# A change to a kernel

A Trainium2 kernel in raw Bass. Each change is traced through the code before it is run; then its result is given, and at the end why.

## The inputs

From the reference program:

~~~python
kernel_name = 'mk_macaron_d1_jaxref_r4_a535d3'
~~~

The reference program's inputs, by name, type and shape:

~~~text
L0_attn_x: float32 [1, 4096, 256]
L0_attn_WQ: float32 [16, 16, 256]
L0_attn_WK: float32 [16, 16, 256]
L0_attn_WV: float32 [16, 16, 256]
L0_attn_WO: float32 [16, 256, 16]
L0_ffn_W_exp: float32 [256, 1024]
L0_ffn_b_exp: float32 [1024]
L0_ffn_up_weights: float32 [10, 512, 2, 2]
L0_ffn_up_bias: float32 [1024]
L0_ffn_down_weights: float32 [10, 512, 2, 2]
L0_ffn_W_con: float32 [1024, 256]
L0_ffn_b_con: float32 [256]
L0_ffn_down_bias: float32 [256]
~~~

## The kernel

This version passes the check below. Parts that the changes do not touch are left out, as marked.

~~~python
import concourse.bass as bass
from concourse import mybir
from contextlib import ExitStack
f32 = mybir.dt.float32
bf16 = mybir.dt.bfloat16
ALU = mybir.AluOpType
ACT = mybir.ActivationFunctionType
AX = mybir.AxisListType
S, D, H, DH = 4096, 256, 16, 16
HID, STAGES = 1024, 10
P = 128
TILE = 512
NT = S // TILE
NB = S // P
BT = TILE // P
DK = D // P
HB = HID // P
INNER = 7
DV = DH + 1
PARTS = 3
GROUPS = 6
SC = GROUPS * DH
SM = SC + PARTS
EPS = 1e-5
CH = [(j, c) for j in range(NT - 1, -1, -1) for c in range(j, -1, -1)]
NCH = len(CH)
LAST = {j: max(n for n, (a, _) in enumerate(CH) if a == j) for j in range(NT)}
NMX = NCH * BT
MX0 = [[(CH.index((j, c)), qs) for c in range(j, -1, -1) for qs in range(BT)] for j in range(NT)]
MX0_START = [sum(len(m) for m in MX0[:j]) for j in range(NT)]
H_AHEAD = 6
MX0_ALL = [i for m in MX0 for i in m]
MX0_FIRST = (BT - 1) * BT
SLICE = 6 * 16
LAG = 2
SB_AT, SA_AT = 2, 28
TB_AT, TA_AT = 4, 30
Q32 = 32
def w_offset(s):
    return 32 * (2 ** s - 1)
MX0_ALONE = MX0_START[NT - 2] + MX0_FIRST
W_LEN = w_offset(INNER)
INNER_DMAS = sum(min(HB, P // 2 ** (s + 1)) for s in range(INNER))
def program(nc, x, w_exp_t, up_w, up_b, down_w, w_con, b_con, down_b, wq, wk, wv, wo, out):
    ctx = ExitStack()
    with ctx:
        def sb(name, shape, dt=f32):
            return ctx.enter_context(nc.sbuf_tensor(name, shape, dt))
        def sem(name):
            return ctx.enter_context(nc.semaphore(name))
        X = sb("X", [P, NB, D])
        OA = sb("OA", [P, NB, D])
        V = sb("V", [P, NB, H, DV])
        QK = sb("QK", [P, 4 * S // 2])
        PG = sb("PG", [P, HB, TILE])
        PB = [[PG[:, 4 * i + 2 * k:4 * i + 2 * k + 2, :] for k in range(2)] for i in range(2)]
        SEL = sb("SEL", [P, Q32])
        VH = sb("VH", [P, NB, DV])
        MU = sb("MU", [P, DK, HID])
        MD = sb("MD", [P, HB, D])
        WQ, WK, WV, WO = (sb(n, [P, DK, D]) for n in ("WQ", "WK", "WV", "WO"))
        XN = sb("XN", [P, BT, D])
        XT = sb("XT", [P, DK, TILE])
        G = PG
        SP3 = [sb(f"SP{i}", [P, PARTS, TILE], bf16) for i in range(2)]
        REST = [sb(f"REST{i}", [P, TILE]) for i in range(2)]
        XN2A, XT2A = (OA[:, 4 * i:4 * i + 4, :] for i in range(2))
        OTS = XT[:, 0, :]
        OS = XN[:, 0, 0:P]
        MASK = sb("MASK", [P, TILE + 3 * P], bf16)
        ident = sb("ident", [P, P])
# ... lines 72 to 74 left out
        DU = sb("DU", [P, 3, 4, 4])
        DD = sb("DD", [P, 3, 4, 4])
        UB = sb("UB", [P, HB])
        GB = sb("GB", [P, HB])
        OB = sb("OB", [P, D])
        OB2 = REST[0][:, 0:D]
        BNS = sb("BNS", [P, NB, 6])
        LN = sb("LN", [P, 4, NB])
        MEAN = sb("MEAN", [P, NB])
        RSTD = sb("RSTD", [P, NB])
        MXP = sb("MXP", [P, NB, NT])
        NEGM = sb("NEGM", [P, 3, NB // 2])
        MP = sb("MP", [P, 2, PARTS, NB // 2], bf16)
        MROW = [sb(f"MROW{i}", [PARTS * NB // 2, P], bf16) for i in range(2)]
        RC = sb("RC", [P, BT])
        PS = ctx.enter_context(nc.psum_tensor("PS", [P, 8 * 512], f32))
        def bank(b, n=512):
            return PS[:, b * 512:b * 512 + n]
        def y_bank(b):
            return bank(6 + b % 2, D)
        TURNS = []
# ... lines 96 to 98 left out
        def turn_bank(kind, i):
            return 2 + TURNS.index((kind, i)) % 3
        def before_in_bank(kind, i):
            n = TURNS.index((kind, i))
            return TURNS[n - 3] if n >= 3 else None
        def qk(i):
            return QK[:, i * (S // 2):(i + 1) * (S // 2)].bitcast(bf16)
# ... lines 106 to 108 left out
        CK, CQ, NK, NQ = (qk(i) for i in range(4))
        oa = OA[:, :, :].rearrange("p a b -> p (a b)")
        vv = V[:, :, :, :].rearrange("p a b c -> p (a b c)")
        g_ = G[:, :, :].rearrange("p a b -> p (a b)")
        def fold_scratch(t):
            o = W_LEN
            return dict(w=t[:, 0:o], a=[t[:, o:o + 1024], t[:, o + 1024:o + 2048]],
                        xa=t[:, o + 2048:o + 2560], xb=t[:, o + 2560:o + 3072], t=t[:, o + 3072:o + 4096])
        FU, FD = fold_scratch(oa), fold_scratch(vv)
        BW = D + 1
        WE = g_[:, 0:HB * BW].rearrange("p (b d) -> p b d", b=HB)
        WC = [t[:, :, :].rearrange("p a b -> p (a b)") for t in (XN, XT)]
        T0 = QK[:, 0:HB * BW].rearrange("p (b d) -> p b d", b=HB)
        T1 = QK[:, HB * BW:2 * HB * BW].rearrange("p (b d) -> p b d", b=HB)
        TT = QK[:, 2 * HB * BW:3 * HB * BW].rearrange("p (b d) -> p b d", b=HB)
        AT = g_[:, 2560:2560 + 1024]
        def wc_block(b):
            return WC[b // 4][:, (b % 4) * D:(b % 4 + 1) * D]
        scratch = {n: nc.dram_tensor(f"{n}_parts", [PARTS, H * DH, S], bf16).ap() for n in "qk"}
        const_rdy, beta_rdy, dve_seq, pool_seq = sem("const_rdy"), sem("beta_rdy"), sem("dve_seq"), sem("pool_seq")
        in_up, in_down, in_we, in_wc, in_d, in_proj, in_bias = (
            sem(n) for n in ("in_up", "in_down", "in_we", "in_wc", "in_d", "in_proj", "in_bias"))
        x_in = [sem(f"x_in{t}") for t in range(NT)]
        a_up, a_down = sem("a_up"), sem("a_down")
        fold_ps, fold_ev, mix_a, mix_v, mu_ps, mu_ev = (
            sem(n) for n in ("fold_ps", "fold_ev", "mix_a", "mix_v", "mu_ps", "mu_ev"))
        at_ps, at_ev, md_ps, md_ev, gb_rdy, ob_rdy = (
            sem(n) for n in ("at_ps", "at_ev", "md_ps", "md_ev", "gb_rdy", "ob_rdy"))
        bns_done, ln_step, var_rdy, std_rdy = sem("bns_done"), sem("ln_step"), sem("var_rdy"), sem("std_rdy")
        xn_rdy, tr_ps, xt_rdy, xb_rdy = sem("xn_rdy"), sem("tr_ps"), sem("xt_rdy"), sem("xb_rdy")
# ... lines 139 to 157 left out
        FREE_Y, FREE_H, FREE_QK, FREE_REST, FREE_V, FREE_MX, FREE_O, FREE_PB = 2, 4, 4, 2, 2, 2, 1, 2
        def seq_f(t):
            return 2 * t - 1 if t else 0
        def seq_p(t):
            return 2 * t + 2 if t < NT - 1 else 2 * NT - 1
        def seq_w(t):
            return 2 * NT + 2 * t
        def seq_f2(t):
            return 2 * NT + 2 * t + 1
        def y_w(t):
            return NT + 2 * t - 1
        def y_f2(t):
            return NT + 2 * t + 2
        Y_W0, Y_LAST = NT, 3 * NT - 1
        def mx0_beside(t):
            late = [(t - 2, i) for i in range(MX0_FIRST, len(MX0[t - 2]))] if t >= 2 else []
            soon = [(t - 1, i) for i in range(min(MX0_FIRST, len(MX0[t - 1])))] if 1 <= t < NT else []
            return late, soon
        x_v = x.rearrange("(t b p) d -> t p b d", p=P, b=BT)
        out_v = out.rearrange("(t b p) d -> t p b d", p=P, b=BT)
        def tile_blocks(t):
            return bass.ds(t * BT, BT) if not isinstance(t, int) else slice(t * BT, (t + 1) * BT)
        def block_at(t, b):
            return bass.ds(t * BT + b, 1) if not isinstance(t, int) else slice(t * BT + b, t * BT + b + 1)
# ... lines 182 to 191 left out
                def over_o(t):
                    return t.rearrange("p (b c) -> p b c", b=HB).unsqueeze(2).to_broadcast([P, HB, 2, n])
# ... lines 194 to 199 left out
        A_FINAL = (INNER - 1) % 2
        def mix_steps(down):
            order = (9, 8, 7) if down else (7, 8, 9)
            wt = DD if down else DU
            for k, s in enumerate(order):
                t = 2 ** (s - INNER)
                for b in range(HB):
                    bit = (b // t) & 1
                    pb = (b // (2 * t)) * t + b % t
                    ia, ib = (bit, 2 + bit) if down else (2 * bit, 2 * bit + 1)
                    yield k, b, b & ~t, b | t, wt[:, s - INNER, pb, ia:ia + 1], wt[:, s - INNER, pb, ib:ib + 1]
        def mix_src(down, k, b):
            if k == 0 and down:
                return wc_block(b)
            w = D if down else BW
            return (T0, T1)[k % 2][:, b, 0:w]
        def mix_dst(down, k, b):
            w = D if down else BW
            return (T1, T0)[k % 2][:, b, 0:w]
        def slot(h, s):
            return (h, s) if s < NCH else (h + 1, s - NCH)
        def tiles_ending(n):
            return [j for j in range(NT) if LAST[j] == n]
        def chain(h, s):
            hh, n = (h, s - 2) if s >= 2 else (h - 1, s - 2 + NCH)
            return [(hh, j) for j in tiles_ending(n)]
        block = ctx.enter_context(nc.Block())
        @block.sync
        def _(sp):
            for i in range(2):
                sp.sem_inc(parts_out[i], 16)
            def inner_weights(src, dst, s, sig):
                n = 2 ** s
                hi = P // (2 * n)
                o = w_offset(s)
                d = dst[:, o:o + HB * n * 4].rearrange("p (b c) -> p b c", b=HB)
                w = src[s].rearrange("(b h c) e -> h b (c e)", b=HB, h=hi)
                if hi <= HB:
                    for k in range(hi):
                        sp.dma_start(d[2 * n * k:2 * n * (k + 1)], w[k:k + 1].to_broadcast([2 * n, HB, n * 4])
                                     ).then_inc(sig, 16)
                else:
                    for b in range(HB):
                        sp.dma_start(d[:, b, :], w[:, b, :].unsqueeze(1).to_broadcast([hi, 2 * n, n * 4])
                                     ).then_inc(sig, 16)
            for s in range(INNER):
                inner_weights(up_w, FU["w"], s, in_up)
            sp.dma_start(WE[:, :, :], w_exp_t.rearrange("(b p) d -> p b d", p=P)).then_inc(in_we, 16)
            for w, d in ((up_w, DU), (down_w, DD)):
                sp.dma_start(d[:, :, :, :], w[INNER:STAGES].rearrange("s (g p) e -> p s g e", p=P)).then_inc(in_d, 16)
            sp.dma_start(UB[:, :], up_b).then_inc(in_d, 16)
            sp.dma_start(OB[:, :], b_con.rearrange("(o d) -> o d", o=1).to_broadcast([P, D])).then_inc(in_bias, 16)
            sp.dma_start(OB2[:, :], down_b.rearrange("(o d) -> o d", o=1).to_broadcast([P, D])).then_inc(in_bias, 16)
            for t in range(NT):
                sp.dma_start(X[:, t * BT:(t + 1) * BT, :], x_v[t]).then_inc(x_in[t], 16)
            for s in range(INNER):
                inner_weights(down_w, FD["w"], s, in_down)
            for i in range(2):
                sp.dma_start(WC[i].rearrange("p (b d) -> p b d", d=D),
                             w_con[i * 512:(i + 1) * 512, :].rearrange("(b p) d -> p b d", p=P)).then_inc(in_wc, 16)
            for d, w in ((WQ, wq), (WK, wk), (WV, wv), (WO, wo)):
                sp.dma_start(d[:, :, :], w.rearrange("(k p) n -> p k n", p=P)).then_inc(in_proj, 16)
            def load_slice(kt, qt, h, j, sig):
                ts = slice(j * TILE, (j + 1) * TILE)
                hs = bass.ds(h * DH, DH) if not isinstance(h, int) else slice(h * DH, (h + 1) * DH)
                def part(name, p0, n, rep):
                    s = scratch[name][p0:p0 + n, hs, ts]
                    return s.to_broadcast([rep, DH, TILE]) if rep > 1 else s
                for dst, name, r0, p0, n, rep in (
                        (kt, "k", 0, 0, 3, 1), (kt, "k", 3, 0, 2, 1), (kt, "k", 5, 0, 1, 1),
                        (qt, "q", 0, 0, 1, 3), (qt, "q", 3, 1, 1, 2), (qt, "q", 5, 2, 1, 1)):
                    g = max(n, rep)
                    if dst is not None:
                        sp.dma_start(dst[r0 * DH:(r0 + g) * DH, ts], part(name, p0, n, rep)).then_inc(sig, 16)
# ... lines 274 to 285 left out
            def load_m(i, g):
                sp.wait_ge(mt_ev, i + 1)
                half = NB // 2
                c0 = (1 - g) * (S // 2)
                for p in range(PARTS):
                    sp.dma_start(CQ[SC + p:SC + p + 1, c0:c0 + S // 2], MROW[g][p * half:(p + 1) * half, :]
                                 ).then_inc(m_ld[g], 16)
# ... lines 293 to 326 left out
        def _(pool):
            seq = [0]
            def link(ins):
                seq[0] += 1
                ins.then_inc(pool_seq, 1)
                pool.wait_ge(pool_seq, seq[0])
            link(nc.gpsimd.memset(ident[:, :], 0.0))
            nc.gpsimd.affine_select(out=ident[:, :], in_=ident[:, :], compare_op=ALU.not_equal, fill=1.0, base=0,
                                    pattern=[[-1, P]], channel_multiplier=1).then_inc(const_rdy, 1)
            link(nc.gpsimd.memset(MASK[:, :], 0.0))
# ... lines 337 to 340 left out
            link(nc.gpsimd.tensor_tensor(SEL[:, :], SEL[:, :], ident[:, 2 * Q32:3 * Q32], ALU.add))
            nc.gpsimd.tensor_tensor(SEL[:, :], SEL[:, :], ident[:, 3 * Q32:4 * Q32], ALU.add).then_inc(const_rdy, 1)
            link(nc.gpsimd.memset(FD["a"][1][:, 0:HB], 1.0))
            pool.wait_ge(beta_rdy, 1)
# ... lines 345 to 347 left out
            def add_bias(t, n):
                pool.wait_ge(xn_rdy, n + 1)
                nc.gpsimd.tensor_tensor(X[:, tile_blocks(t), :], X[:, tile_blocks(t), :],
                                        OB[:, :].unsqueeze(1).to_broadcast([P, BT, D]), ALU.add).then_inc(xb_rdy, 1)
# ... lines 352 to 357 left out
            def copy_v(h, j, done):
                pool.wait_ge(pv_done, done + FREE_PB)
                pool.sem_inc(passed[0], 1)
                hs = slice(h, h + 1) if isinstance(h, int) else bass.ds(h, 1)
                nc.gpsimd.tensor_copy(VH[:, j * BT:(j + 1) * BT, :],
                                      V[:, j * BT:(j + 1) * BT, hs, :].rearrange("p b o v -> p b (o v)")
                                      ).then_inc(vh_rdy, 1)
# ... lines 365 to 391 left out
        def _(act):
# ... lines 393 to 399 left out
            def mix_a_side(down):
                for k, b, ia, ib, wa, wb in mix_steps(down):
                    if b == 0 and (k or down):
                        act.wait_ge(mix_v, HB * (k + 3 * down))
                    nc.scalar.activation(TT[:, b, 0:D if down else BW], mix_src(down, k, ia), ACT.Copy,
                                         scale=wa).then_inc(mix_a, 1)
            mix_a_side(0)
            for i in range(4):
                act.wait_ge(mu_ps, i + 1)
                nc.scalar.activation(MU[:, i // 2, (i % 2) * 512:(i % 2 + 1) * 512], bank(i), ACT.Copy
                                     ).then_inc(mu_ev, 1)
            act.wait_ge(in_wc, 32)
            mix_a_side(1)
            for i in range(2):
                act.wait_ge(at_ps, i + 1)
                nc.scalar.activation(AT[:, i * 512:(i + 1) * 512], bank(4 + i), ACT.Copy).then_inc(at_ev, 1)
            for i in range(4):
                act.wait_ge(md_ps, i + 1)
                nc.scalar.activation(MD[:, 2 * i:2 * i + 2, :].rearrange("p a b -> p (a b)"), bank(4 + i), ACT.Copy,
                                     scale=0.5).then_inc(md_ev, 1)
            def std(k, cols):
                act.wait_ge(var_rdy, k + 1)
                nc.scalar.activation(LN[:, 3, cols], LN[:, 2, cols], ACT.Sqrt).then_inc(std_rdy, 1)
            def gelus(n, y, blocks=range(HB)):
                act.wait_ge(y_ps, y * BT + 1)
                for b in blocks:
                    act.wait_ge(h_ps, n * HB + b + 1)
                    src = bank(turn_bank("h", n * HB + b) if isinstance(n, int) and n < NT else 2 + b % 4)
                    nc.scalar.activation(G[:, b, :], src, ACT.Gelu, bias=GB[:, b:b + 1]
                                         ).then_inc(gelu_done, 1)
            std(0, slice(0, NB))
            act.wait_ge(gb_rdy, 1)
            act.wait_ge(md_ev, 4)
            def high_parts(t):
                for w in range(4):
                    act.wait_ge(parts_out[w % 2], (t * 2 + w // 2) * 16 + 16)
                    act.wait_ge(qk_ps, t * 4 + w + 1)
                    nc.scalar.activation(SP3[w % 2][:, 0, :], bank(turn_bank("qk", t * 4 + w)), ACT.Copy).then_inc(hi_done, 1)
            def take_v(t):
                for b in range(BT):
                    act.wait_ge(v_ps, t * BT + b + 1)
                    nc.scalar.activation(V[:, t * BT + b, :, 0:DH],
                                         y_bank(b).rearrange("p (h v) -> p h v", v=DH), ACT.Copy
                                         ).then_inc(v_ev, 1)
            for t in range(NT + 1):
                if t:
                    std(t, slice(0, BT))
                if t < NT:
                    gelus(t, t, range(H_AHEAD))
                if t:
                    high_parts(t - 1)
                if t < NT:
                    gelus(t, t, range(H_AHEAD, HB))
# ... lines 453 to 456 left out
            def exps(h, n):
                j, c = CH[n]
                act.wait_ge(pv_done, h * NCH + n + 1)
                for half in range(2):
                    q0 = 2 * P if (j == c and half and j) else 0
                    act.wait_ge(st_ps[half], h * NCH + n + 1)
                    nc.scalar.activation(
                        PB[n % 2][half][:, :, q0:TILE],
                        PS[:, half * 1024:half * 1024 + 1024].rearrange("p (k q) -> p k q", k=2)[:, :, q0:TILE],
                        ACT.Exp, scale=1.0 / DH ** 0.5).then_inc(exp_done[half], 1)
            def take_sums(h, j):
                act.wait_ge(pv_done, h * NCH + LAST[j] + 1 + FREE_PB)
                act.wait_ge(os_ps, h * NT + (NT - 1 - j) + 1)
                nc.scalar.activation(OTS[:, :], bank(6), ACT.Copy).then_inc(ot_ev, 1)
            exps(0, 0)
            exps(0, 1)
            def turn(h, more):
                for s in range(LAG, NCH + LAG):
                    if s < NCH or more:
                        exps(*slot(h, s))
                    for j in tiles_ending(s - 1):
                        take_sums(h, j)
# ... lines 479 to 481 left out
            def o_rows(t):
                if not isinstance(t, int):
                    act.wait_ge(tr_ps, seq_w(t - 1) + 1)
                nc.scalar.activation(XN2B[:, :, :], OA[:, tile_blocks(t), :], ACT.Copy).then_inc(or_rdy, 1)
            act.wait_ge(o_ev, H * NT + FREE_O)
            o_rows(0)
            std(NT + 1, slice(0, BT))
            with act.Fori(0, NT - 1) as t:
                o_rows(t + 1)
                gelus(t + NT, y_f2(t) - 1)
                std(t + NT + 2, slice(0, BT))
            gelus(2 * NT - 1, Y_LAST)
        @block.vector
        def _(dve):
            seq = [0]
            def link(ins):
                seq[0] += 1
                ins.then_inc(dve_seq, 1)
                dve.wait_ge(dve_seq, seq[0])
# ... lines 501 to 513 left out
            link(last)
            nc.vector.tensor_scalar(nbeta[:, :], beta[:, :], -1.0, 1.0, ALU.mult, ALU.add).then_inc(beta_rdy, 1)
            dve.wait_ge(beta_rdy, 1)
            dve.wait_ge(in_up, 16 * INNER_DMAS)
            inner_product(nc.vector, FU, link)
            dve.sem_inc(a_up, 1)
            def stats(t, b):
                nc.vector.bn_stats(BNS[:, block_at(t, b), :].rearrange("p o s -> p (o s)"),
                                   X[:, block_at(t, b), :].rearrange("p o d -> p (o d)")).then_inc(bns_done, 1)
            for t in range(NT):
                dve.wait_ge(x_in[t], 16)
                for b in range(BT):
                    stats(t, b)
            def finish_stats(k, cols, w, done, before_std=()):
                def step(ins, n):
                    ins.then_inc(ln_step, 1)
                    dve.wait_ge(ln_step, 5 * k + n)
                L = [LN[:, i, 0:w] for i in range(4)]
                me, mo = BNS[:, cols, 1], BNS[:, cols, 4]
                ve, vo = BNS[:, cols, 2], BNS[:, cols, 5]
                dve.wait_ge(bns_done, done)
                nc.vector.tensor_tensor(L[0], me, mo, ALU.add)
                step(nc.vector.tensor_tensor(L[1], me, mo, ALU.subtract), 1)
                nc.vector.tensor_scalar(MEAN[:, cols], L[0], 0.5, None, ALU.mult)
                step(nc.vector.tensor_tensor(L[2], L[1], L[1], ALU.mult), 2)
                step(nc.vector.tensor_tensor(L[0], ve, vo, ALU.add), 3)
                step(nc.vector.tensor_scalar(L[1], L[0], 1.0 / D, EPS, ALU.mult, ALU.add), 4)
                nc.vector.scalar_tensor_tensor(L[2], L[2], 0.25, L[1], ALU.mult, ALU.add).then_inc(var_rdy, 1)
                for item in before_std:
                    maximum0(*item)
                dve.wait_ge(std_rdy, k + 1)
                step(nc.vector.reciprocal(RSTD[:, cols], L[3]), 5)
            def mix_v_side(down):
                for i, (k, b, ia, ib, wa, wb) in enumerate(mix_steps(down)):
                    if b == 0 and (k or down):
                        dve.wait_ge(mix_v, HB * (k + 3 * down))
                    dve.wait_ge(mix_a, HB * 3 * down + i + 1)
                    nc.vector.scalar_tensor_tensor(mix_dst(down, k, b), mix_src(down, k, ib), wb,
                                                   TT[:, b, 0:D if down else BW], ALU.mult, ALU.add
                                                   ).then_inc(mix_v, 1)
            dve.wait_ge(in_d, 48)
            dve.wait_ge(fold_ev, HB)
            mix_v_side(0)
            dve.wait_ge(mix_v, 3 * HB)
            nc.vector.tensor_tensor(GB[:, :], T1[:, :, D], UB[:, :], ALU.add).then_inc(gb_rdy, 1)
            dve.wait_ge(in_bias, 32)
            link(nc.vector.tensor_tensor(OB[:, :], OB[:, :], OB2[:, :], ALU.add))
            nc.vector.tensor_scalar(OB[:, :], OB[:, :], 0.5, None, ALU.mult).then_inc(ob_rdy, 1)
            dve.wait_ge(mu_ps, 4)
            dve.wait_ge(gb_rdy, 1)
            mix_v_side(1)
            finish_stats(0, slice(0, NB), NB, NB)
            def normalize(dst, t, before):
                if before is not None:
                    dve.wait_ge(tr_ps, before)
                for b in range(BT):
                    last = nc.vector.tensor_scalar(
                        dst[:, b, :], X[:, block_at(t, b), :].rearrange("p o d -> p (o d)"),
                        MEAN[:, block_at(t, b)], RSTD[:, block_at(t, b)], ALU.subtract, ALU.mult)
                last.then_inc(xn_rdy, 1)
            def take_transposed(dst, seq):
                dve.wait_ge(tr_ps, seq + 1)
                for k in range(DK):
                    last = nc.vector.tensor_copy(dst[:, k, :], bank(k))
                last.then_inc(xt_rdy, 1)
            def residual_block(t, y, b, beside=()):
                for item in beside:
                    maximum0(*item)
                dve.wait_ge(y_ps, y * BT + b + 2)
                xb = X[:, block_at(t, b), :].rearrange("p o d -> p (o d)")
                nc.vector.tensor_tensor(xb, y_bank(b), xb, ALU.add).then_inc(y_ev, 1)
            def residual_stats(t, y):
                for b in range(BT):
                    dve.wait_ge(y_ev, y * BT + b + 1 + FREE_Y)
                    stats(t, b)
            def rests(t):
                for w in range(4):
                    u = t * 4 + w
                    dve.wait_ge(hi_done, u + 1)
                    dve.wait_ge(parts_done, u + 1)
                    nc.vector.tensor_tensor(REST[w % 2][:, :], bank(turn_bank("qk", u)), SP3[w % 2][:, 0, :],
                                            ALU.subtract).then_inc(rest_done, 1)
                    dve.wait_ge(rest_done, u + 1 + FREE_QK)
                    nc.vector.tensor_copy(SP3[w % 2][:, 1, :], REST[w % 2][:, :]).then_inc(mid_done, 1)
                    dve.wait_ge(mid_done, u + 1)
                    nc.vector.tensor_tensor(SP3[w % 2][:, 2, :], REST[w % 2][:, :], SP3[w % 2][:, 1, :],
                                            ALU.subtract).then_inc(parts_done, 1)
            def maximum0(j, i):
                n, qs = MX0[j][i]
                maximum(MX0_START[j] + i, n, qs, 5)
            def maximum(seq, n, qs, b):
# ... lines 605 to 607 left out
                if j == c:
# ... lines 609 to 611 left out
                    nc.vector.tensor_tensor_reduce(out=s, in0=s, in1=MASK[:, 3 * P - qs * P:3 * P - qs * P + w],
                                                   scale=1.0, scalar=-3e38, op0=ALU.add, op1=ALU.max,
                                                   accum_out=dst).then_inc(mx_red, 1)
                else:
                    nc.vector.tensor_reduce(dst, bank(b), AX.X, ALU.max).then_inc(mx_red, 1)
            dve.wait_ge(at_ps, 2)
            nc.vector.memset(V[:, :, :, DH:DV], 1.0)
            normalize(XN, 0, None)
            take_transposed(XT, seq_f(0))
            for t in range(NT + 1):
                late, soon = mx0_beside(t)
                if t:
                    finish_stats(t, slice((t - 1) * BT, t * BT), BT, NB + t * BT, late[0:4] if t < NT else ())
                    normalize(XN2A, t - 1, seq_p(t - 2) + 1 if t > 1 else None)
                if t < NT:
                    for item in late[4:8]:
# ... lines 628 to 636 left out
                    normalize(XN, t + 1, seq_f(t) + 1)
                if t + 1 < NT:
                    take_transposed(XT, seq_f(t + 1))
                if t < NT:
                    dve.wait_ge(xb_rdy, t + 1)
                    for b in range(BT):
                        residual_block(t, t, b, soon[BT * (b - 1):BT * b] if b else ())
# ... lines 644 to 647 left out
            dve.wait_ge(v_ev, NT * BT + FREE_V)
            nc.vector.memset(bank(6), 0.0).then_inc(att_init, 1)
            def split_step(g, grp, k):
                i = 2 * g + grp
# ... lines 652 to 667 left out
            def take_rows(i, grp):
                dve.wait_ge(mt_ps, i + 1)
                nc.vector.tensor_copy(MROW[grp][:, :], PS[0:PARTS * NB // 2, 7 * 512 + 256:7 * 512 + 256 + P // 2].bitcast(bf16)
                                      ).then_inc(mt_ev, 1)
            def take_added(h, j):
                q = h * NT + (NT - 1 - j)
                dve.wait_ge(os_ps, q + 2)
                nc.vector.tensor_copy(OS[:, :], bank(7, P)).then_inc(os_ev, 1)
            def take_o(h, j):
                q = h * NT + (NT - 1 - j)
                O = PS[:, 7 * 512 + P:7 * 512 + 2 * P].rearrange("p (b v) -> p b v", v=Q32)
                dve.wait_ge(ot_ps, q + 1)
                dve.wait_ge(o_ev, q + FREE_O)
                nc.vector.reciprocal(RC[:, :], O[:, :, DH]).then_inc(o_rc, 1)
                dve.wait_ge(o_rc, q + 1)
                hs = slice(h * DH, (h + 1) * DH) if isinstance(h, int) else bass.ds(h * DH, DH)
                nc.vector.tensor_tensor(OA[:, j * BT:(j + 1) * BT, hs], O[:, :, 0:DH],
                                        RC[:, :].unsqueeze(2).to_broadcast([P, BT, DH]), ALU.mult).then_inc(o_ev, 1)
# ... lines 686 to 688 left out
            def head_maximum(g, n, qs):
                maximum(g * NMX + n * BT + qs, n, qs, 4 + qs % 2)
# ... lines 691 to 713 left out
            def projected(t, y):
                for b in range(BT):
                    residual_block(t, y, b)
                residual_stats(t, y)
                finish_stats(t + NT + 1, tile_blocks(t), BT, 2 * NB + t * BT + BT)
            take_transposed(XT2B, seq_w(0))
            projected(0, Y_W0)
            normalize(XN, 0, None)
# ... lines 722 to 735 left out
        def _(pe):
# ... lines 737 to 742 left out
            AU, AD = FU["a"][A_FINAL], FD["a"][A_FINAL]
            for b in range(HB):
                mm(bank(b, BW), AU[:, b * P:(b + 1) * P], WE[:, b, :], start=True, stop=True).then_inc(fold_ps, 1)
            pe.wait_ge(fold_ev, HB)
            pe.wait_ge(mix_v, 3 * HB)
            for i in range(4):
                for k in range(4):
                    last = nc.tensor.transpose(PS[:, i * 512 + k * P:i * 512 + (k + 1) * P],
                                               T1[:, (i % 2) * 4 + k, (i // 2) * P:(i // 2 + 1) * P], ident[:, :])
                last.then_inc(mu_ps, 1)
            pe.wait_ge(a_down, 1)
            for i in range(2):
                for k in range(4):
                    b = 4 * i + k
                    last = nc.tensor.transpose(PS[:, (4 + i) * 512 + k * P:(4 + i) * 512 + (k + 1) * P],
                                               AD[:, b * P:(b + 1) * P], ident[:, :])
                last.then_inc(at_ps, 1)
            pe.wait_ge(at_ev, 2)
            pe.wait_ge(mix_v, 6 * HB)
            for i in range(4):
                for k in range(2):
                    b = 2 * i + k
                    last = mm(PS[:, (4 + i) * 512 + k * D:(4 + i) * 512 + (k + 1) * D], AT[:, b * P:(b + 1) * P],
                              T1[:, b, 0:D], start=True, stop=True)
                last.then_inc(md_ps, 1)
            def transposes(src, src_rdy, n, seq):
                pe.wait_ge(src_rdy, n + 1)
                if not (isinstance(seq, int) and seq == 0):
                    pe.wait_ge(xt_rdy, seq)
                for k in range(DK):
                    for b in range(BT):
                        last = nc.tensor.transpose(PS[:, k * 512 + b * P:k * 512 + (b + 1) * P],
                                                   src[:, b, k * P:(k + 1) * P], ident[:, :])
                last.then_inc(tr_ps, 1)
            def turn_free(kind, i):
                before = before_in_bank(kind, i)
                if before and before[0] == "h":
                    pe.wait_ge(gelu_done, before[1] + 1 + FREE_H)
                elif before:
                    pe.wait_ge(rest_done, before[1] + 1 + FREE_QK)
            def up_block(b, dst, beside=()):
                for k in range(DK):
                    last = mm(dst, MU[:, k, b * P:(b + 1) * P], XT[:, k, :],
                              start=(k == 0), stop=(k == DK - 1))
                    if k < DK - 1:
                        for item in beside:
                            maximum0(*item)
                last.then_inc(h_ps, 1)
            def y_block(b, lhs, rhs, nk, beside=()):
                for k in range(nk):
                    last = mm(y_bank(b), lhs[:, k, b * P:(b + 1) * P], rhs[:, k, :],
                              start=(k == 0), stop=(k == nk - 1))
                    if k % 2:
                        for item in beside[k // 2:k // 2 + 1]:
                            maximum0(*item)
                last.then_inc(y_ps, 1)
            def maximum0(j, i):
                seq = MX0_START[j] + i
                if i == 0:
                    pe.wait_ge(ld_nxt[j], SLICE)
                pe.wait_ge(mx_red, seq + FREE_MX)
                maximum(seq, *MX0[j][i], 5)
            def maximum(seq, n, qs, b):
                j, c = CH[n]
                w = (qs + 1) * P if j == c else TILE
                mm(bank(b, w), NQ[0:SC, (BT * j + qs) * P:(BT * j + qs + 1) * P],
                   NK[0:SC, c * TILE:c * TILE + w], start=True, stop=True).then_inc(mx_ps, 1)
            pe.wait_ge(mu_ev, 4)
            pe.wait_ge(md_ev, 4)
            pe.wait_ge(in_proj, 64)
            transposes(XN, xn_rdy, seq_f(0), seq_f(0))
            for t in range(NT + 1):
                late, soon = mx0_beside(t)
                if t < NT:
                    pe.wait_ge(xt_rdy, seq_f(t) + 1)
                    for b in range(H_AHEAD):
                        if t and b == H_AHEAD - 2:
# ... lines 820 to 823 left out
                            maximum0(*item)
                else:
                    transposes(XN2A, xn_rdy, seq_p(t - 1), seq_p(t - 1))
                if t:
                    pe.wait_ge(xt_rdy, seq_p(t - 1) + 1)
                    for w in range(4):
                        u = (t - 1) * 4 + w
                        turn_free("qk", u)
                        for k in range(DK):
                            last = mm(bank(turn_bank("qk", u)), (WQ if w < 2 else WK)[:, k, (w % 2) * P:(w % 2 + 1) * P],
                                      XT2A[:, k, :], start=(k == 0), stop=(k == DK - 1))
                        last.then_inc(qk_ps, 1)
                if t < NT:
                    for b in range(H_AHEAD, HB):
# ... lines 838 to 841 left out
                if t:
                    for b in range(BT):
# ... lines 844 to 847 left out
                        for k in range(DK):
                            last = mm(y_bank(b), XT2A[:, k, b * P:(b + 1) * P], WV[:, k, :],
                                      start=(k == 0), stop=(k == DK - 1))
                        last.then_inc(v_ps, 1)
                if t < NT:
                    pe.wait_ge(gelu_done, t * HB + HB + FREE_H)
                    for b in range(BT):
                        if b < 2 and t:
                            pe.wait_ge(v_ev, (t - 1) * BT + b + 3 + FREE_V)
                        else:
# ... lines 858 to 907 left out
            def add_tiles(h, j, more):
                q = h * NT + (NT - 1 - j)
                if j == NT - 1:
                    pe.wait_ge(mt_ev, 2 * h + 2)
                if j == 3 and more:
                    pe.wait_ge(mt_ev, 2 * h + 3)
                pe.wait_ge(ot_ev, q + 1)
                pe.wait_ge(o_ev, q + FREE_O)
                for b in range(BT):
                    last = mm(PS[b * Q32:(b + 1) * Q32, 7 * 512:7 * 512 + P], SEL[:, :], OTS[:, b * P:(b + 1) * P],
                              start=True, stop=True, skip_group_check=True)
                last.then_inc(os_ps, 1)
            def turn_sums(h, j):
                q = h * NT + (NT - 1 - j)
                pe.wait_ge(os_ev, q + 2)
                nc.tensor.transpose(PS[:, 7 * 512 + P:7 * 512 + 2 * P], OS[:, :], ident[:, :]).then_inc(ot_ps, 1)
            def head_maximum(g, n, qs):
                j, c = CH[n]
                if qs == 0 and j == NT - 1:
                    pe.wait_ge(ld_nxt[c], g * SLICE + SLICE)
                pe.wait_ge(mx_red, g * NMX + n * BT + qs + 1)
                maximum(g * NMX + n * BT + qs, n, qs, 4 + qs % 2)
            def rows(i, grp, evacuated):
                if evacuated is not None:
                    pe.wait_ge(o_ev, evacuated)
                pe.wait_ge(m_rdy, i + 1)
                pe.sem_inc(passed[2], 1)
                nc.tensor.transpose(PS[0:PARTS * NB // 2, 7 * 512 + 256:7 * 512 + 256 + P // 2].bitcast(bf16),
                                    MP[:, grp, :, :].rearrange("p a b -> p (a b)"), identb[:, :]).then_inc(mt_ps, 1)
# ... lines 937 to 975 left out
            def y_blocks(y, blocks, lhs, rhs, nk):
                for b in blocks:
                    pe.wait_ge(y_ev, y * BT + b + 1)
                    y_block(b, lhs, rhs, nk)
            def up2(t, ahead):
                pe.wait_ge(xt_rdy, seq_f2(t) + 1)
                for b in range(HB):
                    if b == 6 and ahead:
                        transposes(XN2B, or_rdy, t + 1, seq_w(t + 1))
                    pe.wait_ge(gelu_done, (t + NT) * HB + b + 1)
                    up_block(b, bank(2 + b % 4))
# ... lines 987 to 1001 left out
def kernel(L0_attn_x, L0_attn_WQ, L0_attn_WK, L0_attn_WV, L0_attn_WO, L0_ffn_W_exp, L0_ffn_b_exp,
# ... lines 1003 to 1006 left out
    def heads_last(w):
        return np.asarray(w).transpose(2, 0, 1).reshape(D, H * DH)
# ... lines 1009 to 1024 left out
    ins = [nc.dram_tensor(n, a.shape, f32, kind="ExternalInput").ap() for n, a in arrays.items()]
    out = nc.dram_tensor("out", (S, D), f32, kind="ExternalOutput").ap()
# ... lines 1027 to 1030 left out
~~~

## The check

Each version is built for the chip and then run in the instruction-level simulator with its race detector on. The run must end, and the outputs must be finite and agree with the reference within bounds. A version can fail by a data race, a semaphore race, a deadlock, NaN or inf, wrong values, a read of memory that it has not written, or a refusal by the build. The simulator fills memory that was never written with NaN and refuses most reads of bytes that still belong to an earlier tile.

## Change 1, to the kernel above

~~~diff
--- before.py
+++ after.py
@@ -40,7 +40,7 @@
     return 32 * (2 ** s - 1)
 MX0_ALONE = MX0_START[NT - 2] + MX0_FIRST
 W_LEN = w_offset(INNER)
-INNER_DMAS = sum(min(HB, P // 2 ** (s + 1)) for s in range(INNER))
+INNER_DMAS = sum(min(2 ** (s + 1), P // 2 ** (s + 1)) for s in range(INNER))
 def program(nc, x, w_exp_t, up_w, up_b, down_w, w_con, b_con, down_b, wq, wk, wv, wo, out):
     ctx = ExitStack()
     with ctx:
@@ -121,7 +121,7 @@
         T0 = QK[:, 0:HB * BW].rearrange("p (b d) -> p b d", b=HB)
         T1 = QK[:, HB * BW:2 * HB * BW].rearrange("p (b d) -> p b d", b=HB)
         TT = QK[:, 2 * HB * BW:3 * HB * BW].rearrange("p (b d) -> p b d", b=HB)
-        AT = g_[:, 2560:2560 + 1024]
+        AT = oa[:, 2 * BT * D:2 * BT * D + 1024]
         def wc_block(b):
             return WC[b // 4][:, (b % 4) * D:(b % 4 + 1) * D]
         scratch = {n: nc.dram_tensor(f"{n}_parts", [PARTS, H * DH, S], bf16).ap() for n in "qk"}
@@ -223,40 +223,39 @@
         def chain(h, s):
             hh, n = (h, s - 2) if s >= 2 else (h - 1, s - 2 + NCH)
             return [(hh, j) for j in tiles_ending(n)]
+        def inner_weights(eng, src, dst, s, sig):
+            n = 2 ** s
+            hi = P // (2 * n)
+            o = w_offset(s)
+            d = dst[:, o:o + HB * n * 4].rearrange("p (b c) -> p b c", b=HB)
+            w = src[s].rearrange("(b h c) e -> h b (c e)", b=HB, h=hi)
+            if hi < 2 * n:
+                for k in range(hi):
+                    eng.dma_start(d[2 * n * k:2 * n * (k + 1)], w[k:k + 1].to_broadcast([2 * n, HB, n * 4])
+                                  ).then_inc(sig, 16)
+            else:
+                for r in range(2 * n):
+                    eng.dma_start(d[r:P:2 * n], w).then_inc(sig, 16)
         block = ctx.enter_context(nc.Block())
         @block.sync
         def _(sp):
             for i in range(2):
                 sp.sem_inc(parts_out[i], 16)
-            def inner_weights(src, dst, s, sig):
-                n = 2 ** s
-                hi = P // (2 * n)
-                o = w_offset(s)
-                d = dst[:, o:o + HB * n * 4].rearrange("p (b c) -> p b c", b=HB)
-                w = src[s].rearrange("(b h c) e -> h b (c e)", b=HB, h=hi)
-                if hi <= HB:
-                    for k in range(hi):
-                        sp.dma_start(d[2 * n * k:2 * n * (k + 1)], w[k:k + 1].to_broadcast([2 * n, HB, n * 4])
-                                     ).then_inc(sig, 16)
-                else:
-                    for b in range(HB):
-                        sp.dma_start(d[:, b, :], w[:, b, :].unsqueeze(1).to_broadcast([hi, 2 * n, n * 4])
-                                     ).then_inc(sig, 16)
             for s in range(INNER):
-                inner_weights(up_w, FU["w"], s, in_up)
+                inner_weights(sp, up_w, FU["w"], s, in_up)
             sp.dma_start(WE[:, :, :], w_exp_t.rearrange("(b p) d -> p b d", p=P)).then_inc(in_we, 16)
             for w, d in ((up_w, DU), (down_w, DD)):
                 sp.dma_start(d[:, :, :, :], w[INNER:STAGES].rearrange("s (g p) e -> p s g e", p=P)).then_inc(in_d, 16)
             sp.dma_start(UB[:, :], up_b).then_inc(in_d, 16)
-            sp.dma_start(OB[:, :], b_con.rearrange("(o d) -> o d", o=1).to_broadcast([P, D])).then_inc(in_bias, 16)
-            sp.dma_start(OB2[:, :], down_b.rearrange("(o d) -> o d", o=1).to_broadcast([P, D])).then_inc(in_bias, 16)
             for t in range(NT):
                 sp.dma_start(X[:, t * BT:(t + 1) * BT, :], x_v[t]).then_inc(x_in[t], 16)
-            for s in range(INNER):
-                inner_weights(down_w, FD["w"], s, in_down)
-            for i in range(2):
-                sp.dma_start(WC[i].rearrange("p (b d) -> p b d", d=D),
-                             w_con[i * 512:(i + 1) * 512, :].rearrange("(b p) d -> p b d", p=P)).then_inc(in_wc, 16)
+                if t == 3:
+                    for i in range(2):
+                        sp.dma_start(WC[i].rearrange("p (b d) -> p b d", d=D),
+                                     w_con[i * 512:(i + 1) * 512, :].rearrange("(b p) d -> p b d", p=P)
+                                     ).then_inc(in_wc, 16)
+            for b, d in ((b_con, OB[:, :]), (down_b, OB2)):
+                sp.dma_start(d, b.rearrange("(o d) -> o d", o=1).to_broadcast([P, D])).then_inc(in_bias, 16)
             for d, w in ((WQ, wq), (WK, wk), (WV, wv), (WO, wo)):
                 sp.dma_start(d[:, :, :], w.rearrange("(k p) n -> p k n", p=P)).then_inc(in_proj, 16)
             def load_slice(kt, qt, h, j, sig):
@@ -330,6 +329,8 @@
                 seq[0] += 1
                 ins.then_inc(pool_seq, 1)
                 pool.wait_ge(pool_seq, seq[0])
+            for s in range(INNER):
+                inner_weights(nc.gpsimd, down_w, FD["w"], s, in_down)
             link(nc.gpsimd.memset(ident[:, :], 0.0))
             nc.gpsimd.affine_select(out=ident[:, :], in_=ident[:, :], compare_op=ALU.not_equal, fill=1.0, base=0,
                                     pattern=[[-1, P]], channel_multiplier=1).then_inc(const_rdy, 1)
@@ -408,15 +409,6 @@
                 act.wait_ge(mu_ps, i + 1)
                 nc.scalar.activation(MU[:, i // 2, (i % 2) * 512:(i % 2 + 1) * 512], bank(i), ACT.Copy
                                      ).then_inc(mu_ev, 1)
-            act.wait_ge(in_wc, 32)
-            mix_a_side(1)
-            for i in range(2):
-                act.wait_ge(at_ps, i + 1)
-                nc.scalar.activation(AT[:, i * 512:(i + 1) * 512], bank(4 + i), ACT.Copy).then_inc(at_ev, 1)
-            for i in range(4):
-                act.wait_ge(md_ps, i + 1)
-                nc.scalar.activation(MD[:, 2 * i:2 * i + 2, :].rearrange("p a b -> p (a b)"), bank(4 + i), ACT.Copy,
-                                     scale=0.5).then_inc(md_ev, 1)
             def std(k, cols):
                 act.wait_ge(var_rdy, k + 1)
                 nc.scalar.activation(LN[:, 3, cols], LN[:, 2, cols], ACT.Sqrt).then_inc(std_rdy, 1)
@@ -427,9 +419,18 @@
                     src = bank(turn_bank("h", n * HB + b) if isinstance(n, int) and n < NT else 2 + b % 4)
                     nc.scalar.activation(G[:, b, :], src, ACT.Gelu, bias=GB[:, b:b + 1]
                                          ).then_inc(gelu_done, 1)
-            std(0, slice(0, NB))
+            act.wait_ge(in_wc, 32)
+            mix_a_side(1)
+            std(0, slice(0, NB // 2))
             act.wait_ge(gb_rdy, 1)
-            act.wait_ge(md_ev, 4)
+            def take_md():
+                for i in range(2):
+                    act.wait_ge(at_ps, i + 1)
+                    nc.scalar.activation(AT[:, i * 512:(i + 1) * 512], bank(6 + i), ACT.Copy).then_inc(at_ev, 1)
+                for i in range(4):
+                    act.wait_ge(md_ps, i + 1)
+                    nc.scalar.activation(MD[:, 2 * i:2 * i + 2, :].rearrange("p a b -> p (a b)"), bank(5 + i % 3), ACT.Copy,
+                                         scale=0.5).then_inc(md_ev, 1)
             def high_parts(t):
                 for w in range(4):
                     act.wait_ge(parts_out[w % 2], (t * 2 + w // 2) * 16 + 16)
@@ -443,9 +444,13 @@
                                          ).then_inc(v_ev, 1)
             for t in range(NT + 1):
                 if t:
-                    std(t, slice(0, BT))
+                    std(t + 1, slice(0, BT))
+                if t == 0:
+                    std(1, slice(0, NB // 2))
                 if t < NT:
                     gelus(t, t, range(H_AHEAD))
+                if t == 0:
+                    take_md()
                 if t:
                     high_parts(t - 1)
                 if t < NT:
@@ -485,11 +490,11 @@
                 nc.scalar.activation(XN2B[:, :, :], OA[:, tile_blocks(t), :], ACT.Copy).then_inc(or_rdy, 1)
             act.wait_ge(o_ev, H * NT + FREE_O)
             o_rows(0)
-            std(NT + 1, slice(0, BT))
+            std(NT + 2, slice(0, BT))
             with act.Fori(0, NT - 1) as t:
                 o_rows(t + 1)
                 gelus(t + NT, y_f2(t) - 1)
-                std(t + NT + 2, slice(0, BT))
+                std(t + NT + 3, slice(0, BT))
             gelus(2 * NT - 1, Y_LAST)
         @block.vector
         def _(dve):
@@ -520,10 +525,12 @@
             def stats(t, b):
                 nc.vector.bn_stats(BNS[:, block_at(t, b), :].rearrange("p o s -> p (o s)"),
                                    X[:, block_at(t, b), :].rearrange("p o d -> p (o d)")).then_inc(bns_done, 1)
-            for t in range(NT):
+            def first_stats(t):
                 dve.wait_ge(x_in[t], 16)
                 for b in range(BT):
                     stats(t, b)
+            for t in range(NT // 2):
+                first_stats(t)
             def finish_stats(k, cols, w, done, before_std=()):
                 def step(ins, n):
                     ins.then_inc(ln_step, 1)
@@ -556,13 +563,10 @@
             mix_v_side(0)
             dve.wait_ge(mix_v, 3 * HB)
             nc.vector.tensor_tensor(GB[:, :], T1[:, :, D], UB[:, :], ALU.add).then_inc(gb_rdy, 1)
-            dve.wait_ge(in_bias, 32)
-            link(nc.vector.tensor_tensor(OB[:, :], OB[:, :], OB2[:, :], ALU.add))
-            nc.vector.tensor_scalar(OB[:, :], OB[:, :], 0.5, None, ALU.mult).then_inc(ob_rdy, 1)
             dve.wait_ge(mu_ps, 4)
             dve.wait_ge(gb_rdy, 1)
             mix_v_side(1)
-            finish_stats(0, slice(0, NB), NB, NB)
+            finish_stats(0, slice(0, NB // 2), NB // 2, NB // 2)
             def normalize(dst, t, before):
                 if before is not None:
                     dve.wait_ge(tr_ps, before)
@@ -614,14 +618,19 @@
                                                    accum_out=dst).then_inc(mx_red, 1)
                 else:
                     nc.vector.tensor_reduce(dst, bank(b), AX.X, ALU.max).then_inc(mx_red, 1)
-            dve.wait_ge(at_ps, 2)
-            nc.vector.memset(V[:, :, :, DH:DV], 1.0)
             normalize(XN, 0, None)
             take_transposed(XT, seq_f(0))
+            dve.wait_ge(in_bias, 32)
+            link(nc.vector.tensor_tensor(OB[:, :], OB[:, :], OB2[:, :], ALU.add))
+            nc.vector.tensor_scalar(OB[:, :], OB[:, :], 0.5, None, ALU.mult).then_inc(ob_rdy, 1)
             for t in range(NT + 1):
                 late, soon = mx0_beside(t)
-                if t:
-                    finish_stats(t, slice((t - 1) * BT, t * BT), BT, NB + t * BT, late[0:4] if t < NT else ())
+                if t == 0:
+                    for i in range(NT // 2, NT):
+                        first_stats(i)
+                    finish_stats(1, slice(NB // 2, NB), NB // 2, NB)
+                else:
+                    finish_stats(t + 1, slice((t - 1) * BT, t * BT), BT, NB + t * BT, late[0:4] if t < NT else ())
                     normalize(XN2A, t - 1, seq_p(t - 2) + 1 if t > 1 else None)
                 if t < NT:
                     for item in late[4:8]:
@@ -637,6 +646,9 @@
                     normalize(XN, t + 1, seq_f(t) + 1)
                 if t + 1 < NT:
                     take_transposed(XT, seq_f(t + 1))
+                if t == 0:
+                    dve.wait_ge(at_ps, 2)
+                    nc.vector.memset(V[:, :, :, DH:DV], 1.0)
                 if t < NT:
                     dve.wait_ge(xb_rdy, t + 1)
                     for b in range(BT):
@@ -715,7 +727,7 @@
                 for b in range(BT):
                     residual_block(t, y, b)
                 residual_stats(t, y)
-                finish_stats(t + NT + 1, tile_blocks(t), BT, 2 * NB + t * BT + BT)
+                finish_stats(t + NT + 2, tile_blocks(t), BT, 2 * NB + t * BT + BT)
             take_transposed(XT2B, seq_w(0))
             projected(0, Y_W0)
             normalize(XN, 0, None)
@@ -750,21 +762,6 @@
                     last = nc.tensor.transpose(PS[:, i * 512 + k * P:i * 512 + (k + 1) * P],
                                                T1[:, (i % 2) * 4 + k, (i // 2) * P:(i // 2 + 1) * P], ident[:, :])
                 last.then_inc(mu_ps, 1)
-            pe.wait_ge(a_down, 1)
-            for i in range(2):
-                for k in range(4):
-                    b = 4 * i + k
-                    last = nc.tensor.transpose(PS[:, (4 + i) * 512 + k * P:(4 + i) * 512 + (k + 1) * P],
-                                               AD[:, b * P:(b + 1) * P], ident[:, :])
-                last.then_inc(at_ps, 1)
-            pe.wait_ge(at_ev, 2)
-            pe.wait_ge(mix_v, 6 * HB)
-            for i in range(4):
-                for k in range(2):
-                    b = 2 * i + k
-                    last = mm(PS[:, (4 + i) * 512 + k * D:(4 + i) * 512 + (k + 1) * D], AT[:, b * P:(b + 1) * P],
-                              T1[:, b, 0:D], start=True, stop=True)
-                last.then_inc(md_ps, 1)
             def transposes(src, src_rdy, n, seq):
                 pe.wait_ge(src_rdy, n + 1)
                 if not (isinstance(seq, int) and seq == 0):
@@ -780,6 +777,24 @@
                     pe.wait_ge(gelu_done, before[1] + 1 + FREE_H)
                 elif before:
                     pe.wait_ge(rest_done, before[1] + 1 + FREE_QK)
+            def fold_down():
+                pe.wait_ge(a_down, 1)
+                for i in range(2):
+                    for k in range(4):
+                        b = 4 * i + k
+                        last = nc.tensor.transpose(PS[:, (6 + i) * 512 + k * P:(6 + i) * 512 + (k + 1) * P],
+                                                   AD[:, b * P:(b + 1) * P], ident[:, :])
+                    last.then_inc(at_ps, 1)
+                pe.wait_ge(at_ev, 2)
+                pe.wait_ge(mix_v, 6 * HB)
+                for i in range(4):
+                    if i == 3:
+                        pe.wait_ge(md_ev, 1)
+                    for k in range(2):
+                        b = 2 * i + k
+                        last = mm(bank(5 + i % 3)[:, k * D:(k + 1) * D], AT[:, b * P:(b + 1) * P],
+                                  T1[:, b, 0:D], start=True, stop=True)
+                    last.then_inc(md_ps, 1)
             def up_block(b, dst, beside=()):
                 for k in range(DK):
                     last = mm(dst, MU[:, k, b * P:(b + 1) * P], XT[:, k, :],
@@ -808,8 +823,6 @@
                 mm(bank(b, w), NQ[0:SC, (BT * j + qs) * P:(BT * j + qs + 1) * P],
                    NK[0:SC, c * TILE:c * TILE + w], start=True, stop=True).then_inc(mx_ps, 1)
             pe.wait_ge(mu_ev, 4)
-            pe.wait_ge(md_ev, 4)
-            pe.wait_ge(in_proj, 64)
             transposes(XN, xn_rdy, seq_f(0), seq_f(0))
             for t in range(NT + 1):
                 late, soon = mx0_beside(t)
@@ -824,7 +837,11 @@
                             maximum0(*item)
                 else:
                     transposes(XN2A, xn_rdy, seq_p(t - 1), seq_p(t - 1))
-                if t:
+                if t == 0:
+                    fold_down()
+                else:
+                    if t == 1:
+                        pe.wait_ge(in_proj, 64)
                     pe.wait_ge(xt_rdy, seq_p(t - 1) + 1)
                     for w in range(4):
                         u = (t - 1) * 4 + w
@@ -851,6 +868,8 @@
                         last.then_inc(v_ps, 1)
                 if t < NT:
                     pe.wait_ge(gelu_done, t * HB + HB + FREE_H)
+                    if t == 0:
+                        pe.wait_ge(md_ev, 4)
                     for b in range(BT):
                         if b < 2 and t:
                             pe.wait_ge(v_ev, (t - 1) * BT + b + 3 + FREE_V)
~~~

### Trace

1. Hunks in order.
 - `INNER_DMAS`: new count of fold-weight DMAs, the target for `in_up`, and presumably for `in_down` on the pool side.
 - `AT` moves from `g_[2560:3584]` to `oa[2048:3072]`.
 - `inner_weights` takes an engine, and its wide case writes partition-strided slices.
 - sync: `in_down` loads leave, `WC` loads go after X tile 3, bias loads follow all X tiles.
 - pool: issues the `down_w` loads into `FD["w"]` (inside V).
 - ACT: `std` is split into two halves with later indices shifted by one; AT/MD evacuation becomes `take_md`, banks 6,7 and 5,6,7, after the first six gelus.
 - DVE: statistics in two halves; the OB sum, V memset and `at_ps` wait move later; `finish_stats` indices shift.
 - PE: the AT/MD work becomes `fold_down` in trip t=0; `md_ev` and `in_proj` waits move.

2. Does the DMA count match? `hi = P // (2 * n)`; `if hi < 2 * n` gives hi DMAs, else 2n. For s=0..6, (2n,hi) = (2,64),(4,32),(8,16),(16,8),(32,4),(64,2),(128,1), giving 2,4,8,8,4,2,1 = 29. The new formula is the minimum of the pair, also 29, so DVE waits for 464 and exactly 464 arrive. The pool wait on `in_down` is in left-out lines.

3. Do the strided writes place the same data? `w` is [hi, 8, n*4], with c = 512/(8·hi) = n. `d[r:P:2*n]` has partitions r, r+2n, ..., which is hi of them, each [8, n*4]. At s=0, r=1: partitions 1,3,...,127 take h=0..63, so partition p takes h = p//2. At s=2: p = r+8h takes h = p//8. The replaced code had p//(2n) as well. The r values cover every partition once. The Trainium skill warns against later dims that step partitions in a DMA; here the partition step is in dim 0 and the later dims stay in the row. The skill's one-row-step rule for dim 0 is stated for compute engines, and this is a DMA.

4. Is a DMA from the Pool queue legal, and is its target free? No cast or transpose, fp32 to fp32, so the software path serves. At s=0 one DMA has 64·8 = 512 runs; at s=6, 128, far below the skill's 65,535 per-engine figure, which is for SP and ACT queues anyway. `FD["w"]` is vv[0:4064]; the pool's ones go to `FD["a"][1]`, at 5088 onward, disjoint. Nothing printed writes V earlier.

5. AT's new place. oa[2048:3072] overlaps `FU["w"]` (0:4064) but not `XN2A` (0:1024) or `XT2A` (1024:2048). The `FU["w"]` readers are the DVE inner product, closed by `dve.sem_inc(a_up, 1)` and the PE fold, `fold_ev`, mix and `mu_ps` chain that ACT has passed. AT could not stay in G, since gelus of tile 0 now precede it and write G[:, 0..5]. PE reads AT only after `pe.wait_ge(at_ev, 2)`. OA's attention use comes far later.

6. Who could overwrite T1 before `fold_down` reads it? T1 is QK[2056:4112], under CK's tail, CQ and NK's head. The slice loads read `scratch`, whose parts derive from `qk_ps` at t=1, issued by PE after `fold_down`; the skill has matmuls completing in program order. Pool mask writing into QK, if any, is left out.

7. Weight staging. WC is XN and XT. `normalize(XN, 0, None)` follows `mix_v_side(1)`, where each DVE step waits `mix_a`, so ACT's reads of `wc_block` are done too. The `at_ps` wait formerly before this normalize protected V, not XN; it now stands immediately before `memset(V[:, :, :, DH:DV])`. `take_v` begins at t=1 and writes columns 0:DH only. Closed.

8. PSUM at t=0. `transposes(XN)` writes banks 0,1 after `mu_ev` 4. Up blocks 0..5 turn through 2,3,4. `fold_down` puts AT transposes in 6,7, whose fold contents left under `fold_ev` HB. The four MD groups use 5,6,7,5. Groups 1 and 2 (banks 6,7) start after `at_ev` 2; group 3 (bank 5) waits `md_ev` 1, the evacuation of group 0. Two start/stop groups share each bank: the skill says a start clears bits, not data, and the first group is already complete. Y blocks use 6,7 after `pe.wait_ge(md_ev, 4)`, which also covers the reading of MD. Maximum bank 5 comes in later trips. No conflict found.

9. Statistics counts. Tiles 0..3 give `bns_done` 16, and `finish_stats(0, ..., NB // 2)` waits 16. Tiles 4..7 raise it to 32, matching `finish_stats(1, ..., NB)`. Trip t uses k=t+1 and waits 32+4t: t=1 waits 36, t=8 waits 64. `ln_step` targets: k=0 ends at 5, k=1 at 10, k=2 at 15, k=9 at 50; `projected(0)` has k=10, ending at 55. ACT issues std 0, 1, then 2..9, then 10, then t+11 in the loop. They agree. Widths: both halves use LN columns 0:16, as ACT does. Can k=1 overwrite LN while ACT reads for k=0? No, `dve.wait_ge(std_rdy, 1)` and ln_step 5 precede it.

10. Does tile use match the halves? Normalize of tile 1 at t=0 reads MEAN/RSTD from half 0; tile 4 is normalized at t=3, after k=1. X tiles 4..7 are read by `first_stats` after `x_in`, before any normalize that lets `add_bias` touch them.

11. Bias. `OB2` is REST[0][:, 0:D]; the sum waits `in_bias` 32 and is linked; `rests` writes REST only from t=1, on the same engine. `ob_rdy` now follows `xn_rdy` 1, while `add_bias` visibly waits only `xn_rdy`. Does Pool still wait for `ob_rdy`? The semaphore exists for a consumer of OB, but its wait is in left-out lines; no verdict can rest there.

12. Deadlock at t=0? ACT: mix down, std 0, std 1, six gelus, `take_md`, two gelus. DVE before k=1 needs `tr_ps` 1, which PE gives after `mu_ev` 4, already issued by ACT. PE up blocks 3..5 need gelus 0..2, available after std 1. `fold_down` needs `a_down`, from Pool, whose printed preconditions are loads and `beta_rdy`, and `mix_v` 48, already reached. `take_md` then frees PE. DVE waits for the second tile's transpose, then `at_ps` 2, both from PE without DVE's memset. No cycle.

13. `in_proj` 64 is awaited at t=1 before WQ and WK; WV and WO come after in PE order. `gb_rdy` is still awaited by ACT before gelus.

14. Weighing: no printed line fails. The riskiest new access is ACT's AT write and PE's T1 read during trip 0; the moved AT range, `at_ev` 2 and the later `qk_ps` chain close it. Residual risk lies in the unseen `ob_rdy` wait and the strided Pool DMAs. The forecast is a pass.

Verdict before the run: it passes the check (chance of passing: 84 in 100).

### Result

The version passed the check.

## Why change 1 passed

A near version failed with a data race:

~~~text
PsumBankConflict: PSUM bank conflict (core 0): PE WRITE(PS) and the earlier Activation READ(PS) both use PSUM bank 4, partitions 0-31, and nothing orders them: the earlier instruction is Activation instruction #64 and engine PE is only synchronized with Activation instructions through #63.
Prior Instruction I-1320 : ACT Activation wait:S[md_ps]>=1 out=[dt.float32@MD_set:[[2048, 128], [1, 512]]] in=[dt.float32@PS_set+2048:[[4096, 128], [1, 512]], 0, 0.5, 0] func=ActivationFunctionType.Copy  update:S[md_ev]++1
[cut]
~~~

From that version to this one (the hunks that bear on the fault; 5 others are left out):

~~~diff
--- before.py
+++ after.py
@@ -427,8 +427,8 @@
                 for i in range(2):
                     act.wait_ge(at_ps, i + 1)
-                    nc.scalar.activation(AT[:, i * 512:(i + 1) * 512], bank(4 + i), ACT.Copy).then_inc(at_ev, 1)
+                    nc.scalar.activation(AT[:, i * 512:(i + 1) * 512], bank(6 + i), ACT.Copy).then_inc(at_ev, 1)
                 for i in range(4):
                     act.wait_ge(md_ps, i + 1)
-                    nc.scalar.activation(MD[:, 2 * i:2 * i + 2, :].rearrange("p a b -> p (a b)"), bank(4 + i), ACT.Copy,
+                    nc.scalar.activation(MD[:, 2 * i:2 * i + 2, :].rearrange("p a b -> p (a b)"), bank(5 + i % 3), ACT.Copy,
                                          scale=0.5).then_inc(md_ev, 1)
             def high_parts(t):
@@ -776,4 +778,22 @@
                 elif before:
                     pe.wait_ge(rest_done, before[1] + 1 + FREE_QK)
+            def fold_down():
+                pe.wait_ge(a_down, 1)
+                for i in range(2):
+                    for k in range(4):
+                        b = 4 * i + k
+                        last = nc.tensor.transpose(PS[:, (6 + i) * 512 + k * P:(6 + i) * 512 + (k + 1) * P],
+                                                   AD[:, b * P:(b + 1) * P], ident[:, :])
+                    last.then_inc(at_ps, 1)
+                pe.wait_ge(at_ev, 2)
+                pe.wait_ge(mix_v, 6 * HB)
+                for i in range(4):
+                    if i == 3:
+                        pe.wait_ge(md_ev, 1)
+                    for k in range(2):
+                        b = 2 * i + k
+                        last = mm(bank(5 + i % 3)[:, k * D:(k + 1) * D], AT[:, b * P:(b + 1) * P],
+                                  T1[:, b, 0:D], start=True, stop=True)
+                    last.then_inc(md_ps, 1)
             def up_block(b, dst, beside=()):
                 for k in range(DK):
@@ -805,20 +825,4 @@
             pe.wait_ge(mu_ev, 4)
             transposes(XN, xn_rdy, seq_f(0), seq_f(0))
-            pe.wait_ge(a_down, 1)
-            for i in range(2):
-                for k in range(4):
-                    b = 4 * i + k
-                    last = nc.tensor.transpose(PS[:, (4 + i) * 512 + k * P:(4 + i) * 512 + (k + 1) * P],
-                                               AD[:, b * P:(b + 1) * P], ident[:, :])
-                last.then_inc(at_ps, 1)
-            pe.wait_ge(at_ev, 2)
-            pe.wait_ge(mix_v, 6 * HB)
-            for i in range(4):
-                for k in range(2):
-                    b = 2 * i + k
-                    last = mm(PS[:, (4 + i) * 512 + k * D:(4 + i) * 512 + (k + 1) * D], AT[:, b * P:(b + 1) * P],
-                              T1[:, b, 0:D], start=True, stop=True)
-                last.then_inc(md_ps, 1)
-            pe.wait_ge(in_proj, 64)
             for t in range(NT + 1):
                 late, soon = mx0_beside(t)
~~~

The easiest place to break is the PSUM bank that the MD fold borrows while the tile loop uses banks 2, 3 and 4.

In the near version ACT evacuated MD from `bank(4 + i)`. The message shows the first such read: `PS_set+2048` is bank 4, waiting `md_ps` 1 and raising `md_ev`. PE entered the trip loop after the fold with no wait on `md_ev`, only `in_proj`. The third up block of tile 0 turns into bank 4 and has no predecessor there, so `turn_free` waits for nothing. That block is likely the PE write; the excerpt does not name it. PE was synchronized through Activation #63, likely the second AT copy behind `at_ev` 2, not #64.

The original kernel was protected by `pe.wait_ge(md_ev, 4)` before its first tile transposes.

This version uses `bank(5 + i % 3)`, banks 5, 6 and 7, outside the turn banks. Bank 5's reuse has `if i == 3:` `pe.wait_ge(md_ev, 1)`, and the Y blocks in 6 and 7 come after `pe.wait_ge(md_ev, 4)`. The deciding rule is the message's: two engines in one bank and the same 32-partition quadrant need an order. The PSUM page also says such a collision raises an error and corrupts data on the chip.

The trace in hindsight. The forecast was right. Step 8 decided it: turn banks 2, 3, 4 against MD banks 5, 6, 7, `md_ev` 1 before bank 5's second group, `md_ev` 4 before the Y blocks. Step 6 is false where it puts T1 "under CK's tail": CK is QK[0:2048] and T1 is QK[2056:4112], so it lies in CQ and NK's head only; the conclusion is unaffected. Steps 11 and 12 rested partly on left-out lines, Pool's `ob_rdy` wait and `a_down`. The pass settles the `ob_rdy` doubt and the strided Pool DMA doubt for the simulator only. Recounted and correct: 29 DMAs and 464, `bns_done` 16, 32, 36 and 64, `ln_step` 55, `mix_v` 48.

To carry over. When a PE setup phase and its ACT evacuation move beside a loop with rotating PSUM banks, and the wait between them is moved later, list the banks of both and check that every reuse of a shared bank is still ordered after the evacuation, for example by a wait on the evacuation semaphore.
